# A change to a kernel

A Trainium2 kernel in raw Bass. Each change is traced through the code before it is run; then its result is given, and at the end why.

## The inputs

From the reference program:

~~~python
kernel_name = 'mk_flamingo_gated_d2_seqx_r8_b63ef2'
~~~

The reference program's inputs, by name, type and shape:

~~~text
x: float32 [8, 256, 256]
ctx_2048: float32 [8, 64, 256]
g_xattn: float32 [2]
g_ffn: float32 [2]
L0_xattn_Wq: float32 [256, 256]
L0_xattn_Wg: float32 [256, 256]
L0_xattn_bg: float32 [256]
L0_xattn_Wkv: float32 [512, 256]
L0_xattn_Wo: float32 [256, 256]
L0_ffn_router_w: float32 [8, 256]
L0_ffn_w_gate: float32 [8, 256, 176]
L0_ffn_w_up: float32 [8, 256, 176]
L0_ffn_w_down: float32 [8, 176, 256]
L0_ffn_sw_gate: float32 [256, 704]
L0_ffn_sw_up: float32 [256, 704]
L0_ffn_sw_down: float32 [704, 256]
L0_ffn_shared_gate_w: float32 [256]
L1_xattn_Wq: float32 [256, 256]
L1_xattn_bq: float32 [256]
L1_xattn_Wkv: float32 [256, 512]
L1_xattn_bkv: float32 [512]
L1_xattn_Wp: float32 [256, 256]
L1_xattn_bp: float32 [256]
L1_ffn_router_w: float32 [16, 256]
L1_ffn_gate_w: float32 [16, 176, 256]
L1_ffn_up_w: float32 [16, 176, 256]
L1_ffn_down_w: float32 [16, 256, 176]
L1_ffn_shared_gate_w: float32 [704, 256]
L1_ffn_shared_up_w: float32 [704, 256]
L1_ffn_shared_down_w: float32 [256, 704]
L1_ffn_se_gate_w: float32 [1, 256]
~~~

## The kernel

This version passes the check below. Parts that the changes do not touch are left out, as marked.

~~~python
from contextlib import ExitStack
import concourse.bass as bass
from concourse import mybir
F32 = mybir.dt.float32
F16 = mybir.dt.float16
I32 = mybir.dt.int32
U32 = mybir.dt.uint32
ACT = mybir.ActivationFunctionType
ALU = mybir.AluOpType
AX = mybir.AxisListType.X
P = 128
D = 256
# ... lines 13 to 22 left out
        self.sem, self.start = sem, start
def gated_flamingo(nc, a, out, stage=99):
    T = a["x"].shape[0]
    NT = T // P
# ... lines 27 to 39 left out
    E = (a["gu0"].shape[0], a["gu1"].shape[0])
    TOPK = (2, 4)
    NG = tuple(((T * TOPK[l] + E[l] * (P - 1)) // P + 1) // 2 for l in range(2))
# ... lines 43 to 45 left out
    with ExitStack() as ctx:
# ... lines 47 to 51 left out
        x_sb = sb("x_sb", [P, NT, D])
# ... lines 53 to 64 left out
        rw = [sb(f"rw{l}", [P, 2, C, E[l] + 1], F16) for l in range(2)]
# ... lines 66 to 80 left out
        xnf = sb("xnf", [P, NT, D])
        Kpad = xnf[:, :, :].rearrange("p t d -> p (t d)").bitcast(F16).rearrange("p (h k) -> p h k", h=HEADS)
# ... lines 83 to 89 left out
        nmr = sb("nmr", [P, NT])
# ... lines 91 to 93 left out
        mv = sb("mv", [P, NT, 2])
# ... lines 95 to 97 left out
        rstd = sb("rstd", [P, NT])
# ... lines 99 to 127 left out
        experts_ready = [sem(f"experts_ready{l}") for l in range(2)]
# ... lines 129 to 143 left out
        def at_least(eng, s, base, n):
            if isinstance(base, int) and base + n <= 0:
                return
            assert isinstance(base, int) or n > 0, "a wait on a register's value has to be positive"
            if isinstance(s, Count):
                s, n = s.sem, n + s.start
            if isinstance(base, int):
                if base + n > 0:
                    eng.wait_ge(s, base + n)
            else:
                eng.wait_ge(s, base + n)
        def meet(eng, n):
            eng.drain().then_inc(phase, 1)
            eng.wait_ge(phase, 3 * n)
        w0f, w1f, ctxf = reg32[:, 0:2560], reg32[:, 2560:4608], reg32[:, 4608:5632]
        rwf = [reg32[:, 5632:5632 + C * 9], reg32[:, 5664:5664 + C * 17]]
        def inside(base, s, lo, hi):
            return not isinstance(base, int) or lo <= base + s < hi
        def bc(ap, n):
            return ap.unsqueeze(len(ap.shape)).broadcast_to(list(ap.shape) + [n])
        kv_ps = sem("kv_ps"); kv_parts = sem("kv_parts"); kv_k = sem("kv_k"); kv_kh = sem("kv_kh")
        kv_kl = sem("kv_kl"); sum_ps = sem("sum_ps"); sum_f = sem("sum_f"); sum_hi = sem("sum_hi")
        nm_ready = sem("nm_ready")
        a_xn = sem("a_xn"); a_xT = sem("a_xT"); a_xh = sem("a_xh"); a_xl = sem("a_xl"); a_qg = sem("a_qg")
        a_act = sem("a_act"); a_phi = sem("a_phi"); a_phih = sem("a_phih"); a_phil = sem("a_phil")
        a_nd = sem("a_nd"); a_og = sem("a_og"); a_ogT = sem("a_ogT"); a_ogh = sem("a_ogh")
        a_ogl = sem("a_ogl"); a_out = sem("a_out"); a_x = sem("a_x")
        la_e, la_r, la_phi, la_att, la_og = (low32[:, i] for i in range(5))
        la_t = (low32[:, 5], low32[:, 6])
        la_z = sm[:, 0:2, :]
        la_x = [(wkh[:, 2 * u], wkh[:, 2 * u + 1]) for u in range(2)]
        la_ph, la_pl, la_oh, la_ol = (wkh[:, 4 + i] for i in range(4))
        z_eps = sb("z_eps", [P, 1])
        def stats(*tiles):
            nc.vector.drain()
            for n, t in enumerate(tiles):
                nc.vector.bn_stats(bst[:, n, :], x_sb[:, t, :])
            nc.vector.drain()
            for n, t in enumerate(tiles):
                nc.vector.bn_aggr(mv[:, t, :], bst[:, n, :])
        def stats_end(n):
            nc.vector.drain()
            nc.vector.tensor_scalar(ve[:, :], mv[:, :, 1], LN_EPS, None, ALU.add).then_inc(stats_ready, 1)
        def mm3(out_, lhs, rhs, more=False, begun=False):
            for c in range(C):
                for n, (i, j) in enumerate(HL):
                    last = nc.tensor.matmul(out_, lhs(i, c), rhs(j, c), start=(c == 0 and n == 0 and not begun),
                                            stop=(c == C - 1 and n == 2 and not more))
            return last
        KSH = SFULL + 1
        BLK = T // 512
        def both(name, *first):
            s = sem(name)
            return Count(s, 0), Count(s, first[0])
        r_xn = both("r_xn", NT // 2)
        r_xT = both("r_xT", NT // 2)
        r_xh = both("r_xh", NT // 2)
# ... lines 201 to 206 stand in the diff
        r_sel = both("r_sel", 1)
        r_count = both("r_count", 1)
        r_slots = both("r_slots", 1)
        s_gu = both("s_gu", BLK * KSH)
        s_silu = both("s_silu", BLK * KSH)
        s_h = both("s_h", BLK * KSH)
        s_hh = both("s_hh", BLK * KSH)
        s_hl = both("s_hl", BLK * KSH)
        s_d = both("s_d", BLK * KSH)
        s_accr = both("s_accr", BLK)
        e_xT = both("e_xT", NG[0])
        e_xh = both("e_xh", NG[0])
        e_xl = both("e_xl", NG[0])
        e_gu = both("e_gu", NG[0])
        e_silu = both("e_silu", NG[0])
        e_h = both("e_h", NG[0])
        e_hT = both("e_hT", NG[0])
        e_hh = both("e_hh", NG[0])
        e_hl = both("e_hl", NG[0])
        e_d = both("e_d", NG[0])
        e_y = both("e_y", NG[0])
        e_ld = list(zip(*(both(f"e_ld{u}", 16 * (NG[0] // 2)) for u in range(2))))
        e_st = list(zip(*(both(f"e_st{u}", 16 * (NG[0] // 2)) for u in range(2))))
        RING = (4, 2)
        c_ld = list(zip(*(both(f"c_ld{r}", 16 * TOPK[0] * NT // RING[0]) for r in range(RING[0]))))
        c_used = both("c_used", NT)
        scattered = both("scattered", 16 * NT * TOPK[0])
        def route_pe(pe, l):
            n = E[l] + 1
# ... lines 236 to 241 stand in the diff
                            last = nc.tensor.transpose(PS[:, j % 2, c * TB + i * P:c * TB + (i + 1) * P],
                                                       xnf[:, 2 * j + i, c * P:(c + 1) * P], idf[:, :])
                    last.then_inc(r_xT[l].sem, 1)
                if j >= 1:
                    at_least(pe, r_xl[l], 0, j)
                    at_least(pe, r_lgc[l], 0, j - 2)
                    for i in range(2):
                        t = 2 * (j - 1) + i
                        last = mm3(PS[:, 2 + (j - 1) % 2, i * n:(i + 1) * n], lambda i, c: xnT[:, i, c, t * P:(t + 1) * P],
                                   lambda j, c: rw[l][:, j, c, :])
                    last.then_inc(r_lg[l].sem, 1)
            at_least(pe, r_sel[l], 0, 1)
            cnt = PS[:, 0, 0:(NT + 1) * E[l]]
            nc.tensor.matmul(cnt, tri[:, :], selm[:, :, 0:E[l]], start=True, stop=False, skip_group_check=True)
            for t in range(NT):
                last = nc.tensor.matmul(PS[:, 0, (t + 1) * E[l]:(NT + 1) * E[l]], ones_h[:, :],
                                        selm[:, t:t + 1, 0:E[l]].broadcast_to([P, NT - t, E[l]]),
                                        start=False, stop=(t == NT - 1), skip_group_check=True)
            last.then_inc(r_count[l].sem, 1)
            meet(pe, 3 + 4 * l)
        def route_act(act, l):
            act.wait_ge(rstd_ready, 2 + 2 * l)
# ... lines 264 to 273 stand in the diff
                                         PS[:, (j - 1) % 2, :].rearrange("p (c n) -> p c n", c=C), ACT.Copy).then_inc(r_xh[l].sem, 1)
            at_least(act, r_shift[l], 0, 1)
            nc.scalar.activation(ex[:, :, 0:E[l]], ex[:, :, 0:E[l]], ACT.Exp)
            nc.scalar.activation(sm[:, 1, :], lg[:, :, E[l]], ACT.Exp, scale=-1.0).then_inc(r_exp[l].sem, 1)
            meet(act, 3 + 4 * l)
        def route_dve(dve, l):
            n, k_ = E[l], TOPK[l]
# ... lines 281 to 287 stand in the diff
                                            xnT[:, 0, :, j * TB:(j + 1) * TB], ALU.subtract).then_inc(r_xl[l].sem, 1)
                if j >= 1:
                    at_least(dve, r_lg[l], 0, j)
                    nc.vector.tensor_scalar(lg[:, 2 * j - 2:2 * j, 0:n + 1],
                                            PS[:, 2 + (j - 1) % 2, 0:2 * (n + 1)].rearrange("p (i e) -> p i e", i=2),
                                            1 / SW, None, ALU.mult).then_inc(r_lgc[l].sem, 1)
            dve.drain()
            L = lg[:, :, 0:n]
            flat = wk1[:, :, :].rearrange("p a b -> p (a b)")
            M = NT * n
            hot = flat[:, 0:k_ * M].rearrange("p (k t e) -> p k t e", k=k_, e=n)
            left = flat[:, 1024:1024 + M].rearrange("p (t e) -> p t e", e=n)
            tied = flat[:, 1536:1536 + M].rearrange("p (t e) -> p t e", e=n)
            prod = flat[:, 1024:1024 + k_ * M].rearrange("p (k t e) -> p k t e", k=k_, e=n)
            for k in range(k_):
                src = L if k == 0 else left
                nc.vector.tensor_reduce(sm[:, 0, :], src, AX, ALU.max)
                dve.drain()
                if k == 0:
                    nc.vector.tensor_tensor(ex[:, :, 0:n], L, bc(sm[:, 0, :], n), ALU.subtract).then_inc(r_shift[l].sem, 1)
                nc.vector.tensor_tensor(tied, src, bc(sm[:, 0, :], n), ALU.is_equal)
                dve.drain()
                nc.vector.tensor_tensor(tied, tied, order[:, 0:n].unsqueeze(1).broadcast_to([P, NT, n]), ALU.mult)
                dve.drain()
                nc.vector.tensor_reduce(sm[:, 8, :], tied, AX, ALU.max)
                dve.drain()
                nc.vector.tensor_tensor(hot[:, k], tied, bc(sm[:, 8, :], n), ALU.is_equal)
                dve.drain()
                nc.vector.scalar_tensor_tensor(left, hot[:, k], -3e38, src, ALU.mult, ALU.add)
                dve.drain()
            nc.vector.tensor_scalar(selm[:, 0:NT, 0:n], left, -1.5e38, None, ALU.is_lt).then_inc(r_sel[l].sem, 1)
            at_least(dve, r_exp[l], 0, 1)
            dve.drain()
            for k in range(k_):
                nc.vector.tensor_tensor(prod[:, k], hot[:, k], ex[:, :, 0:n], ALU.mult)
            dve.drain()
            nc.vector.tensor_reduce(wsel[:, 0:k_, :], prod, AX, ALU.add)
            dve.drain()
            if l == 0:
                nc.vector.tensor_tensor(sm[:, 2, :], wsel[:, 0, :], wsel[:, 1, :], ALU.add)
            else:
                nc.vector.tensor_reduce(sm[:, 2, :], ex[:, :, 0:n], AX, ALU.add)
            nc.vector.tensor_scalar(sm[:, 1, :], sm[:, 1, :], 1.0, None, ALU.add)
            dve.drain()
            nc.vector.reciprocal(sm[:, 2, :], sm[:, 2, :])
            nc.vector.reciprocal(sm[:, 1, :], sm[:, 1, :])
            dve.drain()
            for k in range(k_):
                nc.vector.scalar_tensor_tensor(wsel[:, k, :], wsel[:, k, :], tgw[:, 2 + l:3 + l], sm[:, 2, :],
# ... lines 337 to 385 left out
        def ffn_pool(pl, l):
            at_least(pl, r_slots[l], 0, 1)
            pl.wait_ge(zeroed[l], 16)
            for t in range(NT):
                for k in range(TOPK[l]):
                    nc.gpsimd.indirect_dma_start(xs[l][:, :], bass.IndirectOffsetOnAxis(ap=slotu[:, k, t:t + 1], axis=0),
                                                 xnf[:, t, :], None).then_inc(scattered[l].sem, 16)
            for u in range(2):
                at_least(pl, e_st[l][u], 0, 16 * (NG[l] // 2))
            for t in range(NT):
                r = t % RING[l]
                at_least(pl, c_used[l], 0, t + 1 - RING[l])
# ... lines 398 to 401 left out
        HALF = BLK // 2 * KSH
        def halves(half, fn):
            for s in range(half * HALF, (half + 1) * HALF + 1):
                fn(s, s < (half + 1) * HALF, s > half * HALF)
        def ffn_pe(pe, l):
# ... lines 407 to 429 left out
            pe.wait_ge(experts_ready[l], 1)
# ... lines 431 to 439 left out
            def experts(base, s):
                j = slice(2 * (base + s), 2 * (base + s) + 2) if isinstance(base, int) else bass.ds(base * 2 + 2 * s, 2)
                return nc.values_load_multi_w_load_instructions(
                    texp[0:1, j], [mybir.EngineType.PE], min_val=0, max_val=E[l] - 1,
                    skip_runtime_bounds_check_because="the table's entries are clamped to E - 1 where it is written")[1]
# ... lines 445 to 460 left out
                            last = nc.tensor.transpose(PS[0:EC, 6, (2 * n + c) * P:(2 * n + c + 1) * P],
                                                       wk1[:, 3 - u, n * EI + c * EC:n * EI + (c + 1) * EC], idf[:, :])
                    last.then_inc(e_hT[l].sem, 1)
                if inside(base, s, 2, NG[l] + 2):
                    e = experts(base, s - 2)
                    at_least(pe, e_y[l], base, s - 2)
                    for n in range(2):
                        last = mm3(PS[:, 7, n * D:(n + 1) * D],
                                   lambda i, c: wkh[0:EC, 4 + 2 * u + i, (2 * n + c) * P:(2 * n + c + 1) * P],
                                   lambda h, c: DN[l][:, bass.ds(e[n], 1), h, c, :].rearrange("p o n -> p (o n)"))
                    last.then_inc(e_d[l].sem, 1)
            transposes(0, 0)
            steps(pe, NG[l] + 2, 2, 4, 3, group)
            pe.drain().then_inc(experts_used, 1)
            at_least(pe, e_y[l], 0, NG[l])
            halves(1, shared_step)
            pe.drain().then_inc(shared_used, 1)
            meet(pe, 4 + 4 * l)
        def ffn_act(act, l):
            def shared_step(s, front, back):
                if front:
                    u, k = s % 2, s % KSH
                    r = P if k < SFULL else SREM
                    at_least(act, s_gu[l], 0, s + 1)
                    at_least(act, s_h[l], 0, s - 1)
                    nc.scalar.activation(wk1[0:r, u, :], PS[0:r, 2 * u, :], ACT.Silu, scale=1 / SW).then_inc(s_silu[l].sem, 1)
                    at_least(act, s_h[l], 0, s + 1)
                    at_least(act, s_d[l], 0, s - 1)
                    nc.scalar.activation(wkh[0:r, u, :], wk1[0:r, 2 + u, :], ACT.Copy).then_inc(s_hh[l].sem, 1)
            halves(0, shared_step)
            def high_x(base, s):
                at_least(act, e_xT[l], base, s + 1)
                nc.scalar.activation(wkh[:, 2 * (s % 2), :], PS[:, 4 + s % 2, :], ACT.Copy).then_inc(e_xh[l].sem, 1)
            def group(base, s):
                u = s % 2
                if inside(base, s, 0, NG[l] - 1):
                    high_x(base, s + 1)
                if inside(base, s, 0, NG[l]):
                    at_least(act, e_gu[l], base, s + 1)
                    at_least(act, e_h[l], base, s - 1)
                    nc.scalar.activation(wk1[:, u, 0:EG].rearrange("p (n i) -> p n i", n=2), PS[:, 2 * u:2 * u + 2, 0:EI],
                                         ACT.Silu, scale=1 / SW).then_inc(e_silu[l].sem, 1)
                if inside(base, s, 1, NG[l] + 1):
                    at_least(act, e_hT[l], base, s)
                    nc.scalar.activation(wkh[0:EC, 6 - 2 * u, :], PS[0:EC, 6, :], ACT.Copy).then_inc(e_hh[l].sem, 1)
            high_x(0, 0)
            steps(act, NG[l] + 1, 2, 4, 2, group)
            halves(1, shared_step)
            meet(act, 4 + 4 * l)
        def ffn_dve(dve, l):
            def shared_out(b):
                at_least(dve, s_d[l], 0, (b + 1) * KSH)
                for i in range(4):
                    t = 4 * b + i
                    last = nc.vector.scalar_tensor_tensor(x_sb[:, t, :], PS[:, 4 + i, 0:D], sgate[:, t:t + 1], x_sb[:, t, :],
                                                          ALU.mult, ALU.add)
                last.then_inc(s_accr[l].sem, 1)
            def combine(t):
                r = t % RING[l]
                at_least(dve, c_ld[l][r], 0, 16 * TOPK[l] * (t // RING[l] + 1))
                for k in range(TOPK[l]):
                    dve.drain()
                    last = nc.vector.scalar_tensor_tensor(x_sb[:, t, :], xg[:, r * TOPK[l] + k, :], wsel[:, k, t:t + 1],
                                                          x_sb[:, t, :], ALU.mult, ALU.add)
                last.then_inc(c_used[l].sem, 1)
            def shared_step(s, front, back):
                u, k, b = s % 2, s % KSH, s // KSH
                if front:
                    r = P if k < SFULL else SREM
                    at_least(dve, s_silu[l], 0, s + 1)
                    at_least(dve, s_hh[l], 0, s - 1)
                    up = PS[0:r, 2 * u + 1, :] if k < SFULL else PS[SREM:2 * SREM, 2 * u, :]
                    nc.vector.scalar_tensor_tensor(wk1[0:r, 2 + u, :], up, 1 / SW, wk1[0:r, u, :],
                                                   ALU.mult, ALU.mult).then_inc(s_h[l].sem, 1)
                    at_least(dve, s_hh[l], 0, s + 1)
                    at_least(dve, s_d[l], 0, s - 1)
                    nc.vector.tensor_tensor(wkh[0:r, 2 + u, :], wk1[0:r, 2 + u, :], wkh[0:r, u, :],
                                            ALU.subtract).then_inc(s_hl[l].sem, 1)
                if back and k == 0:
# ... lines 540 to 552 stand in the diff
                nc.vector.tensor_tensor(wkh[:, 2 * (s % 2) + 1, :], PS[:, 4 + s % 2, :], wkh[:, 2 * (s % 2), :],
                                        ALU.subtract).then_inc(e_xl[l].sem, 1)
            def group(base, s):
                u = s % 2
                if inside(base, s, 0, NG[l] - 1):
                    low_x(base, s + 1)
                if inside(base, s, 0, NG[l]):
                    at_least(dve, e_silu[l], base, s + 1)
                    nc.vector.scalar_tensor_tensor(wk1[:, 2 + u, 0:EG].rearrange("p (n i) -> p n i", n=2),
                                                   PS[:, 2 * u:2 * u + 2, EI:EG], 1 / SW,
                                                   wk1[:, u, 0:EG].rearrange("p (n i) -> p n i", n=2),
                                                   ALU.mult, ALU.mult).then_inc(e_h[l].sem, 1)
                if inside(base, s, 1, NG[l] + 1):
                    at_least(dve, e_hh[l], base, s)
                    nc.vector.tensor_tensor(wkh[0:EC, 7 - 2 * u, :], PS[0:EC, 6, :], wkh[0:EC, 6 - 2 * u, :],
                                            ALU.subtract).then_inc(e_hl[l].sem, 1)
                if inside(base, s, 2, NG[l] + 2):
                    at_least(dve, e_d[l], base, s - 1)
                    at_least(dve, e_st[l][u], base * 8, 16 * ((s - 2) // 2))
                    nc.vector.tensor_copy(xg[:, 4 + 2 * u:6 + 2 * u, :].rearrange("p n d -> p (n d)"), PS[:, 7, :])\
                        .then_inc(e_y[l].sem, 1)
# ... lines 574 to 585 stand in the diff
        q_xn = sem("q_xn"); q_xT = sem("q_xT"); q_xh = sem("q_xh"); q_xl = sem("q_xl"); q_ps = sem("q_ps")
        q_int = sem("q_int"); q_T = sem("q_T"); q_ready = sem("q_ready")
        h_qk = sem("h_qk"); h_max = sem("h_max"); h_exp = sem("h_exp"); h_int = sem("h_int"); h_pT = sem("h_pT")
        h_pc = sem("h_pc"); h_pv = sem("h_pv")
        o_norm = sem("o_norm"); o_T = sem("o_T"); o_hi = sem("o_hi"); o_lo = sem("o_lo"); o_y = sem("o_y"); o_x = sem("o_x")
        PAIRS = HEADS // 2
        NQ = NT * PAIRS
        q_row = xn32[:, 0:D]
        q_f = xn32[:, D:2 * D]
        q_t = xn32[:, 2 * D:3 * D]
        o_n = xn32[:, 3 * D:4 * D]
        q_hl = xn32[:, 4 * D:5 * D].bitcast(F16).rearrange("p (h n) -> p h n", h=2)
        o_hl = xn32[:, 5 * D:6 * D].bitcast(F16).rearrange("p (h n) -> p h n", h=2)
        q_i = xn32[:, 6 * D:7 * D].bitcast(F16)
        q_iT = [xn32[:, (7 + u) * D:(8 + u) * D].bitcast(F16).rearrange("p (g n) -> p g n", g=4) for u in range(2)]
        small = xn32[:, 9 * D:10 * D].rearrange("p (a h) -> p a h", h=HEADS)
        q_s = [small[:, 2 + u] for u in range(2)]
        q_ns = [small[:, 4 + u] for u in range(2)]
        o_sum = [small[:, 6 + u] for u in range(2)]
        h_mx = [small[:, 8 + u, 0:2] for u in range(2)]
        h_nb = [small[:, 10 + u, 0:2] for u in range(2)]
        h_e = [wk1[:, 2 * u:2 * u + 2] for u in range(2)]
        h_p = [wkh[:, 2 * u:2 * u + 2] for u in range(2)]
        h_T = [wkh[:, 4 + 2 * u:6 + 2 * u] for u in range(2)]
        def attn1_keys_pe(pe):
            for m in range(C):
                last = mm3(PS[:, 6 + m, :], lambda i, c: wa1[:, i, c, 2 * D + m * P:2 * D + (m + 1) * P],
                           lambda j, c: ctxT[:, j, c, :])
            last.then_inc(p_v, 1)
            for t in range(KT):
                mm3(PS[:, t, 0:D], lambda i, c: ctxT[:, i, c, t * P:(t + 1) * P],
                    lambda j, c: wa1[:, j, c, D:2 * D]).then_inc(p_k, 1)
            pe.wait_ge(p_vq, 1)
            for m in range(C):
                for t in range(KT):
                    last = nc.tensor.transpose(PS[:, 6 + m, :].bitcast(F16)[:, t * P:(t + 1) * P],
                                               wkh[:, m, t * P:(t + 1) * P], idh[:, :])
            last.then_inc(p_vT, 1)
            for t in range(KT):
                pe.wait_ge(p_kq, t + 1)
                if t >= 2:
                    pe.wait_ge(p_kd, t - 1)
                for g in range(4):
                    last = nc.tensor.transpose(PS[:, 4 + t % 2, :].bitcast(F16)[:, g * P:(g + 1) * P],
                                               wkh[:, 4 + t, g * P:(g + 1) * P], idh[:, :])
                last.then_inc(p_kT, 1)
        def attn1_keys_act(act):
            act.wait_ge(p_vT, 1)
            for m in range(C):
# ... lines 635 to 647 left out
        def quantise(dve, x_, y_, s_, r_, n, scale=1.0):
# ... lines 649 to 651 left out
            nc.vector.tensor_scalar(s_, s_, scale / 127.0, 1e-8, ALU.mult, ALU.max)
# ... lines 653 to 655 left out
            if scale != 1.0:
                nc.vector.tensor_scalar(r_, r_, scale, None, ALU.mult)
# ... lines 658 to 660 left out
        def attn1_keys_dve(dve):
# ... lines 662 to 677 left out
            for t in range(KT):
# ... lines 679 to 692 left out
                nc.vector.tensor_tensor(kk[:, :, 1, :], k3, kk[:, :, 0, :], ALU.subtract).then_inc(p_kq, 1)
# ... lines 694 to 798 left out
        def attn1_act(act):
# ... lines 800 to 809 left out
            def exponentials(base, s):
# ... lines 811 to 814 left out
                for h in range(2):
                    head = 2 * pair + h
                    last = nc.scalar.activation(h_e[u][:, h, :], PS[:, 2 * u + h, :], ACT.Exp, bias=h_nb[u][:, h:h + 1],
                                                scale=q_s[v][:, head:head + 1], accum_out=o_sum[v][:, head:head + 1])
# ... lines 819 to 825 left out
            def output_high(tb, ts):
                at_least(act, o_T, tb, ts + 1)
                at_least(act, o_y, tb, ts)
                for c in range(C):
                    last = nc.scalar.activation(o_hl[:, 0, c * P:(c + 1) * P], PS[:, 7, c * P:(c + 1) * P], ACT.Copy,
                                                scale=sv[:, c:c + 1])
# ... lines 832 to 849 left out
        def attn1_dve(dve):
# ... lines 851 to 853 left out
            def queries(tb, ts):
                at_least(dve, q_xT, tb, ts)
                nc.vector.tensor_scalar(q_row, row_of(tb, ts, x_sb), row_of(tb, ts, mv)[:, 0:1],
                                        row_of(tb, ts, rstd)[:, 0:1] if not isinstance(tb, int) else rstd[:, tb + ts:tb + ts + 1],
                                        ALU.subtract, ALU.mult).then_inc(q_xn, 1)
            def queries_low(tb, ts):
                at_least(dve, q_xh, tb, ts + 1)
                at_least(dve, q_ps, tb, ts)
                nc.vector.tensor_tensor(q_hl[:, 1, :], PS[:, 7, 0:D], q_hl[:, 0, :], ALU.subtract).then_inc(q_xl, 1)
# ... lines 863 to 899 left out
            def output_low(tb, ts):
                at_least(dve, o_hi, tb, ts + 1)
                at_least(dve, o_y, tb, ts)
                for c in range(C):
                    last = nc.vector.scalar_tensor_tensor(o_hl[:, 1, c * P:(c + 1) * P], PS[:, 7, c * P:(c + 1) * P],
                                                          sv[:, c:c + 1], o_hl[:, 0, c * P:(c + 1) * P],
                                                          ALU.mult, ALU.subtract)
                last.then_inc(o_lo, 1)
            def update(tb, ts):
                at_least(dve, o_y, tb, ts + 1)
                xt = row_of(tb, ts, x_sb)
# ... lines 911 to 918 left out
                nc.vector.tensor_copy(row_of(tb, ts, mv), mv1[:, :])
# ... lines 920 to 946 left out
        def _(sp):
# ... lines 948 to 951 left out
            sp.dma_start(x_sb[:, :, :], a["x"].rearrange("(t p) d -> p t d", p=P)).then_inc(ld_x, 16)
# ... lines 953 to 963 left out
            if stage >= 3:
# ... lines 965 to 972 left out
            def load_layer(l, r0):
                g = a[f"sgu{l}"].rearrange("(c p) n -> p c n", c=C)
                for n in range(4):
                    load(n, (r0, 0), g[:, n // 2:n // 2 + 1, (n % 2) * (SG // 2):(n % 2 + 1) * (SG // 2)], SG // 2)
                d = a[f"sdn{l}"][0:SFULL * P, :].rearrange("(c p) n -> p c n", p=P)
                load(0, (r0, 1), d[:, 0:2, :], 2 * D)
                load(1, (r0, 1), d[:, 2:4, :], 2 * D)
                load(2, (r0, 1), d[:, 4:5, :], D)
                load(3, (r0, 1), a[f"sdn{l}"][SFULL * P:, :].unsqueeze(1), D, SREM)
                def two_experts(base, s):
                    for k in range(2):
                        e = base * 2 + 2 * s + k if isinstance(base, int) else bass.ds(base * 2 + (2 * s + k), 1)
                        ge = a[f"gu{l}"][e] if isinstance(base, int) else a[f"gu{l}"][e, :, :].rearrange("o h n -> (o h) n")
                        de = a[f"dn{l}"][e] if isinstance(base, int) else a[f"dn{l}"][e, :, :].rearrange("o h n -> (o h) n")
                        load(2 * k, (base, r0 + 2 + s), ge.rearrange("(c p) n -> p c n", c=C), 2 * EG)
                        load(2 * k + 1, (base, r0 + 2 + s), de.rearrange("(c p) n -> p c n", c=2), 2 * D, EC)
                steps(sp, E[l] // 2, 1, 0, 0, two_experts)
            if stage >= 3:
                load_layer(0, 0)
                ffn_dma(sp, 0)
            if stage >= 6:
                load_layer(1, 2 + E[0] // 2)
                ffn_dma(sp, 1)
                for t in range(NT):
                    at_least(sp, c_used[1], 0, t + 1)
                    sp.dma_start(out.rearrange("(t p) d -> t p d", p=P)[t], x_sb[:, t, :]).then_inc(out_done, 16)
                sp.wait_ge(out_done, 16 * NT)
            else:
                sp.wait_ge(phase, 3 * {0: 1, 1: 2, 2: 3, 3: 4, 4: 6, 5: 7}[stage])
                sp.dma_start(out.rearrange("(t p) d -> p t d", p=P), x_sb[:, :, :]).then_inc(out_done, 16)
                sp.wait_ge(out_done, 16)
        def split_on_pool(pl, slot, seen, cols, hi, lo, rows=P):
            pl.wait_ge(stg_loaded[slot], seen)
            w = stg[0:rows, slot, 0:cols]
            s = swb[0:rows, 0:1].broadcast_to([rows, cols])
            nc.gpsimd.tensor_tensor(hi, w, s, ALU.mult)
            nc.gpsimd.tensor_tensor(w, w, s, ALU.mult)
            pl.drain()
            return nc.gpsimd.tensor_tensor(lo, w, hi, ALU.subtract).then_inc(stg_split[slot], 1)
        def split_layer(pl, l, r0):
            if l == 1:
                pl.wait_ge(shared_used, 1)
            for n in range(4):
                cols = slice((n % 2) * (SG // 2), (n % 2 + 1) * (SG // 2))
                split_on_pool(pl, n, 16 * (r0 + 1), SG // 2, sgu[:, 0, n // 2, cols], sgu[:, 1, n // 2, cols])
            for n in range(2):
                split_on_pool(pl, n, 16 * (r0 + 2), 2 * D, sdn[:, 0, 2 * n:2 * n + 2, :].rearrange("p c n -> p (c n)"),
                              sdn[:, 1, 2 * n:2 * n + 2, :].rearrange("p c n -> p (c n)"))
            split_on_pool(pl, 2, 16 * (r0 + 2), D, sdn[:, 0, 4, :], sdn[:, 1, 4, :])
            split_on_pool(pl, 3, 16 * (r0 + 2), D, sdn[0:SREM, 0, 5, :], sdn[0:SREM, 1, 5, :], SREM)
# ... lines 1023 to 1035 stand in the diff
            nc.gpsimd.memset(swb[:, :], SW)
            nc.gpsimd.memset(mhalf[:, :], -0.5)
            nc.gpsimd.memset(idf[:, :], 0.0)
            nc.gpsimd.memset(ones_h[:, :], 1.0)
            nc.gpsimd.memset(headmask[:, :], 1.0)
            nc.gpsimd.memset(lower[:, :, :], 1.0)
            nc.gpsimd.memset(selm[:, :, :], 0.0)
            nc.gpsimd.iota(texp[:, :], pattern=[[1, max(NS)]], base=0, channel_multiplier=0)
            pl.drain()
            nc.gpsimd.affine_select(out=idf[:, :], in_=idf[:, :], compare_op=ALU.not_equal, fill=1.0, base=0,
                                    pattern=[[-1, P]], channel_multiplier=1)
            nc.gpsimd.affine_select(out=tri[:, :], in_=ones_h[:, :], compare_op=ALU.is_gt, fill=0.0, base=0,
                                    pattern=[[1, P]], channel_multiplier=-1)
            hm = headmask[:, :].rearrange("p (b d) -> p b d", d=HD)
            nc.gpsimd.affine_select(out=hm, in_=hm, compare_op=ALU.is_ge, fill=0.0, base=0,
                                    pattern=[[-HD, P // HD], [0, HD]], channel_multiplier=1)
            nc.gpsimd.affine_select(out=lower[:, :, :], in_=lower[:, :, :], compare_op=ALU.is_gt, fill=0.0, base=0,
                                    pattern=[[1, 16], [-1, 16]], channel_multiplier=0)
            nc.gpsimd.tensor_copy(tileno[:, :], texp[:, :])
            for e in range(16):
                nc.gpsimd.memset(order[:, e:e + 1], float(16 - e))
            pl.drain()
            nc.gpsimd.affine_select(out=hm, in_=hm, compare_op=ALU.is_ge, fill=0.0, base=HD - 1,
                                    pattern=[[HD, P // HD], [0, HD]], channel_multiplier=-1)
            nc.gpsimd.tensor_copy(idh[:, :], idf[:, :])
            pl.drain().then_inc(const_ready, 1)
            for n in range(1 if stage < 2 else 2 if stage < 4 else 3 if stage < 5 else 4):
                if n == 1 and stage >= 3:
                    split_layer(pl, 0, 0)
                if n == 2:
                    ffn_pool(pl, 0)
                if n == 3 and stage >= 6:
# ... lines 1068 to 1073 stand in the diff
                ffn_pool(pl, 1)
        @block.scalar
        def _(act):
            act.wait_ge(ld_ctx, 16)
            nc.scalar.activation(ctxT[:, 0].rearrange("p c n -> p (c n)"), ctxf, ACT.Copy).then_inc(hi_done, 1)
            act.wait_ge(ld_w0, 16)
            nc.scalar.activation(wa0[:, 0].rearrange("p c n -> p (c n)"), w0f, ACT.Copy, scale=SW).then_inc(hi_done, 1)
            act.wait_ge(ld_w1, 16)
            nc.scalar.activation(wa1[:, 0].rearrange("p c n -> p (c n)"), w1f, ACT.Copy, scale=SW).then_inc(hi_done, 1)
            act.wait_ge(ld_rw, 32)
            for l in range(2):
                nc.scalar.activation(rw[l][:, 0].rearrange("p c n -> p (c n)"), rwf[l], ACT.Copy, scale=SW).then_inc(hi_done, 1)
            act.wait_ge(ld_small, 112)
            nc.scalar.activation(tg[:, :], g4[:, :], ACT.Tanh).then_inc(tg_ready, 1)
            for t in range(KT + 1):
                u = t % 2
                if t < KT:
                    act.wait_ge(kv_ps, t + 1)
                    if t >= 2:
                        act.wait_ge(sum_ps, t - 1)
                    nc.scalar.activation(wk1[:, 2 * u, 0:D], PS[:, u, 0:D], ACT.Exp, scale=1 / SW)
                    nc.scalar.activation(wk1[:, 2 * u, D:2 * D], PS[:, u, 0:D], ACT.Relu, scale=1 / SW)
                    nc.scalar.activation(wkh[:, 2 * u, 0:D], PS[:, u, D:2 * D], ACT.Copy, scale=1 / SW).then_inc(kv_parts, 1)
                    act.wait_ge(kv_k, t + 1)
                    nc.scalar.activation(wkh[:, 2 * u + 1, 0:D], wk1[:, 2 * u + 1, 0:D], ACT.Copy).then_inc(kv_kh, 1)
                for b in (2 * t - 2, 2 * t - 1) if t >= 1 else ():
                    act.wait_ge(sum_f, b + 1)
                    nc.scalar.activation(KV[:, 0, b].rearrange("p m k e -> p (m k e)"), la_t[b % 2],
                                         ACT.Copy).then_inc(sum_hi, 1)
            meet(act, 1)
            if stage >= 1:
                act.wait_ge(nm_ready, 1)
                def normalise(base, s):
                    at_least(act, a_xT, base, s - 1)
                    for i in range(2):
                        if isinstance(base, int):
                            t = 2 * (base + s) + i
                            xt, r, m = x_sb[:, t, :], rstd[:, t:t + 1], nmr[:, t:t + 1]
                        else:
                            t = bass.ds(base * 2 + (2 * s + i), 1)
                            xt, r, m = x_sb[:, t, :].rearrange("p o d -> p (o d)"), rstd[:, t], nmr[:, t]
                        last = nc.scalar.activation(xnf[:, 2 * (s % 2) + i, :], xt, ACT.Identity, bias=m, scale=r)
                    last.then_inc(a_xn, 1)
                def high_x(base, s):
                    at_least(act, a_xT, base, s + 1)
                    nc.scalar.activation(la_x[s % 2][0], PS[:, 0, :], ACT.Copy).then_inc(a_xh, 1)
                def batch(base, s):
                    if inside(base, s, 0, NB - 1):
                        high_x(base, s + 1)
                    if inside(base, s, 0, NB - 2):
                        normalise(base, s + 2)
# ... lines 1125 to 1128 left out
                    if inside(base, s, 0, NB):
                        at_least(act, a_qg, base, s + 1)
                        at_least(act, a_phi, base, s)
                        nc.scalar.activation(la_e, PS[:, 1, :], ACT.Exp, scale=1 / SW)
                        nc.scalar.activation(la_r, PS[:, 1, :], ACT.Relu, scale=1 / SW)
                        at_least(act, a_og, base, s - 1)
                        nc.scalar.activation(la_t[s % 2], PS[:, 2, :], ACT.Tanh, scale=0.5 / SW).then_inc(a_act, 1)
# ... lines 1136 to 1138 left out
                normalise(0, 0)
                normalise(0, 1)
# ... lines 1141 to 1143 left out
            if stage >= 2:
                route_act(act, 0)
            if stage >= 3:
                ffn_act(act, 0)
            if stage >= 4:
                attn1_act(act)
            if stage >= 5:
                route_act(act, 1)
            if stage >= 6:
                ffn_act(act, 1)
        @block.vector
        def _(dve):
            nc.vector.memset(z_eps[:, :], Z_EPS)
            dve.wait_ge(hi_done, 1)
            nc.vector.tensor_tensor(ctxT[:, 1].rearrange("p c n -> p (c n)"), ctxf,
                                    ctxT[:, 0].rearrange("p c n -> p (c n)"), ALU.subtract).then_inc(lo_done, 1)
            for n, (w, f) in enumerate(((wa0, w0f), (wa1, w1f), (rw[0], rwf[0]), (rw[1], rwf[1]))):
                dve.wait_ge(hi_done, n + 2)
                nc.vector.scalar_tensor_tensor(w[:, 1].rearrange("p c n -> p (c n)"), f, SW,
                                               w[:, 0].rearrange("p c n -> p (c n)"), ALU.mult, ALU.subtract)\
# ... lines 1164 to 1170 left out
            nc.vector.tensor_tensor(bgh[:, 1, :], bg[:, :], bgh[:, 0, :], ALU.subtract)
# ... lines 1172 to 1175 left out
            def keys_halves(t):
# ... lines 1177 to 1180 left out
                nc.vector.scalar_tensor_tensor(wkh[:, 2 * u, D:2 * D], PS[:, u, D:2 * D], 1 / SW, wkh[:, 2 * u, 0:D],
                                               ALU.mult, ALU.subtract)
                dve.wait_ge(kv_kh, t + 1)
                nc.vector.tensor_tensor(wkh[:, 2 * u + 1, D:2 * D], wk1[:, 2 * u + 1, 0:D], wkh[:, 2 * u + 1, 0:D],
                                        ALU.subtract).then_inc(kv_kl, 1)
            def sums(t):
                dve.wait_ge(sum_ps, t + 1)
                for b in (2 * t, 2 * t + 1):
# ... lines 1189 to 1192 left out
                    nc.vector.tensor_tensor(KV[:, 1, b].rearrange("p m k e -> p (m k e)"), la_t[b % 2],
                                            KV[:, 0, b].rearrange("p m k e -> p (m k e)"), ALU.subtract)
            for t in range(KT):
                keys_halves(t)
                dve.wait_ge(ld_x, 16)
                stats(*range(NT // KT * t, NT // KT * (t + 1)))
# ... lines 1199 to 1203 left out
            if stage >= 1:
                dve.wait_ge(rstd_ready, 1)
                nc.vector.scalar_tensor_tensor(nmr[:, :], mv[:, :, 0], -1.0, rstd[:, :], ALU.mult, ALU.mult)\
                    .then_inc(nm_ready, 1)
                def low_x(base, s):
                    at_least(dve, a_xh, base, s + 1)
                    nc.vector.tensor_tensor(la_x[s % 2][1], PS[:, 0, :], la_x[s % 2][0], ALU.subtract).then_inc(a_xl, 1)
                def batch(base, s):
# ... lines 1212 to 1226 left out
                    if inside(base, s, 2, NB + 2):
                        at_least(dve, a_ogh, base, s - 1)
                        nc.vector.tensor_tensor(la_ol, PS[:, 5, :], la_oh, ALU.subtract).then_inc(a_ogl, 1)
                    if inside(base, s, 0, NB):
# ... lines 1231 to 1235 left out
                        nc.vector.tensor_tensor(la_pl, la_phi, la_ph, ALU.subtract).then_inc(a_phil, 1)
                    if inside(base, s, 2, NB + 2):
                        at_least(dve, a_out, base, s - 1)
                        t = 2 * (s - 2)
                        xt = x_sb[:, t:t + 2, :].rearrange("p t d -> p (t d)")
                        nc.vector.scalar_tensor_tensor(xt, PS[:, 6, :], tg[:, 0:1], xt, ALU.mult, ALU.add).then_inc(a_x, 1)
                        stats(t, t + 1)
# ... lines 1243 to 1246 left out
            if stage >= 2:
                route_dve(dve, 0)
            if stage >= 3:
                ffn_dve(dve, 0)
            if stage >= 4:
                attn1_dve(dve)
            if stage >= 5:
                route_dve(dve, 1)
            if stage >= 6:
                ffn_dve(dve, 1)
        @block.tensor
        def _(pe):
# ... lines 1259 to 1286 left out
            if stage >= 1:
                def tokens(base, s):
                    at_least(pe, a_xn, base, s + 1)
                    at_least(pe, a_xl, base, s)
                    for i in range(2):
                        for c in range(C):
                            last = nc.tensor.transpose(PS[:, 0, c * TB + i * P:c * TB + (i + 1) * P],
                                                       xnf[:, 2 * (s % 2) + i, c * P:(c + 1) * P], idf[:, :])
# ... lines 1295 to 1349 left out
            if stage >= 2:
                route_pe(pe, 0)
            if stage >= 3:
                ffn_pe(pe, 0)
            if stage >= 4:
                attn1_pe(pe)
            if stage >= 5:
                route_pe(pe, 1)
            if stage >= 6:
# ... lines 1359 to 1399 left out
~~~

## The check

Each version is built for the chip and then run in the instruction-level simulator with its race detector on. The run must end, and the outputs must be finite and agree with the reference within bounds. A version can fail by a data race, a semaphore race, a deadlock, NaN or inf, wrong values, a read of memory that it has not written, or a refusal by the build. The simulator fills memory that was never written with NaN and refuses most reads of bytes that still belong to an earlier tile.

## Change 1, to the kernel above

~~~diff
--- before.py
+++ after.py
@@ -201,6 +201,7 @@
         r_xl = both("r_xl", NT // 2)
         r_lg = both("r_lg", NT // 2)
         r_lgc = both("r_lgc", NT // 2)
+        r_xd = both("r_xd", NT // 2)
         r_nm = both("r_nm", 1)
         r_shift = both("r_shift", 1)
         r_exp = both("r_exp", 1)
@@ -236,6 +237,7 @@
             for j in range(NT // 2 + 1):
                 if j < NT // 2:
                     at_least(pe, r_xn[l], 0, j + 1)
+                    at_least(pe, r_xd[l], 0, j + 1)
                     at_least(pe, r_xl[l], 0, j - 1)
                     for c in range(C):
                         for i in range(2):
@@ -264,10 +266,9 @@
             at_least(act, r_nm[l], 0, 1)
             for j in range(NT // 2 + 1):
                 if j < NT // 2:
-                    for t in (2 * j, 2 * j + 1):
-                        last = nc.scalar.activation(xnf[:, t, :], x_sb[:, t, :], ACT.Identity, bias=nmr[:, t:t + 1],
-                                                    scale=rstd[:, t:t + 1])
-                    last.then_inc(r_xn[l].sem, 1)
+                    t = 2 * j
+                    nc.scalar.activation(xnf[:, t, :], x_sb[:, t, :], ACT.Identity, bias=nmr[:, t:t + 1],
+                                         scale=rstd[:, t:t + 1]).then_inc(r_xn[l].sem, 1)
                 if j >= 1:
                     at_least(act, r_xT[l], 0, j)
                     nc.scalar.activation(xnT[:, 0, :, (j - 1) * TB:j * TB],
@@ -281,7 +282,13 @@
             dve.wait_ge(rstd_ready, 2 + 2 * l)
             nc.vector.scalar_tensor_tensor(nmr[:, :], mv[:, :, 0], -1.0, rstd[:, :], ALU.mult, ALU.mult)\
                 .then_inc(r_nm[l].sem, 1)
+            def normalise(t):
+                nc.vector.tensor_scalar(xnf[:, t, :], x_sb[:, t, :], mv[:, t, 0:1], rstd[:, t:t + 1],
+                                        ALU.subtract, ALU.mult).then_inc(r_xd[l].sem, 1)
+            normalise(1)
             for j in range(NT // 2 + 1):
+                if j + 1 < NT // 2:
+                    normalise(2 * j + 3)
                 if j < NT // 2:
                     at_least(dve, r_xh[l], 0, j + 1)
                     nc.vector.tensor_tensor(xnT[:, 1, :, j * TB:(j + 1) * TB], PS[:, j % 2, :].rearrange("p (c n) -> p c n", c=C),
@@ -540,13 +547,11 @@
                     shared_out(b - 1)
                 if front and s > HALF:
                     i = s - HALF - 1
-                    if l == 0:
-                        for t in range(2 * i, min(2 * i + 2, NT)):
-                            combine(t)
-                        if i in (2, 4, 6):
-                            stats(*range(2 * i - 4, 2 * i))
-                    else:
-                        combine(i)
+                    before, now = (min(NT, 8 * j // 5) if l == 0 else max(0, j - 1) for j in (max(i - 1, 0), i))
+                    for t in range(before, now):
+                        combine(t)
+                        if l == 0 and t % 4 == 3 and t < NT - 4:
+                            stats(*range(t - 3, t + 1))
             halves(0, shared_step)
             def low_x(base, s):
                 at_least(dve, e_xh[l], base, s + 1)
@@ -574,12 +579,11 @@
             low_x(0, 0)
             steps(dve, NG[l] + 2, 2, 4, 3, group)
             halves(1, shared_step)
+            for t in range(NT if l == 0 else HALF - 2, NT):
+                combine(t)
             if l == 0:
                 stats(*range(NT - 4, NT))
                 stats_end(2)
-            else:
-                for t in range(HALF - 1, NT):
-                    combine(t)
             meet(dve, 4 + 4 * l)
         p_v = sem("p_v"); p_vq = sem("p_vq"); p_vT = sem("p_vT"); p_vd = sem("p_vd"); p_k = sem("p_k")
         p_kq = sem("p_kq"); p_kT = sem("p_kT"); p_kd = sem("p_kd"); p_zero = sem("p_zero")
@@ -1023,13 +1027,16 @@
             pl.drain().then_inc(shared_ready[l], 1)
             if l == 1:
                 pl.wait_ge(experts_used, 1)
-            for e in range(E[l]):
+            split_experts(pl, l, r0, 0, E[l] - 2 if l == 0 else E[l])
+        def split_experts(pl, l, r0, first, end):
+            for e in range(first, end):
                 k, seen = e % 2, 16 * (r0 + 3 + e // 2)
                 split_on_pool(pl, 2 * k, seen, 2 * EG, GU[l][:, e, 0].rearrange("p c n -> p (c n)"),
                               GU[l][:, e, 1].rearrange("p c n -> p (c n)"))
                 split_on_pool(pl, 2 * k + 1, seen, 2 * D, DN[l][:, e, 0].rearrange("p c n -> p (c n)"),
                               DN[l][:, e, 1].rearrange("p c n -> p (c n)"), EC)
-            pl.drain().then_inc(experts_ready[l], 1)
+            if end == E[l]:
+                pl.drain().then_inc(experts_ready[l], 1)
         @block.gpsimd
         def _(pl):
             nc.gpsimd.memset(zero[:, :], 0.0).then_inc(const_ready, 1)
@@ -1068,6 +1075,8 @@
                     split_layer(pl, 1, 2 + E[0] // 2)
                 pl.wait_ge(stats_ready, n + 1)
                 nc.gpsimd.tensor_tensor(rstd[:, :], ve[:, :], mhalf[:, :], ALU.pow).then_inc(rstd_ready, 1)
+                if n == 1 and stage >= 3:
+                    split_experts(pl, 0, 0, E[0] - 2, E[0])
             if stage == 3:
                 ffn_pool(pl, 0)
             if stage >= 6:
~~~

### Trace

1. The hunks in order.
 - Hunk 1 adds a counter pair `r_xd`, with offset `NT // 2` for layer 1.
 - Hunk 2 (`route_pe`) adds a PE wait on `r_xd` before the transposes of pair j.
 - Hunk 3 (`route_act`): ACT normalises only tile 2j into `xnf`.
 - Hunk 4 (`route_dve`): DVE normalises the odd tiles into `xnf`, reading `x_sb`, `mv`, `rstd`.
 - Hunk 5 (`shared_step` of `ffn_dve`) gives a new schedule of `combine(t)` and `stats`, touching `x_sb`, `xg`, `c_ld`, `c_used`, `bst`, `mv`.
 - Hunk 6 changes the tail after `halves(1, shared_step)`.
 - Hunk 7 separates `split_experts` from `split_layer`, touching `stg`, `GU`, `DN`, `experts_ready`.
 - Hunk 8 splits the last two layer 0 experts after the second `rstd`.

2. Constants. `load_layer` takes `d[:, 0:2]`, `d[:, 2:4]`, `d[:, 4:5]` of `SFULL * P` rows, so SFULL = 5 and KSH = 6. The old stats groups (0-3, 4-7, 8-11, then NT-4..NT-1) give NT = 16, so T = 2048, BLK = 4, HALF = 12. `rwf` widths C*9 and C*17 give E = (8, 16).

3. Hunks 1, 2 and 4, counts. `normalise(1)`, then tiles 2j+3 for j = 0..6, that is 3, 5, ..., 15: eight increments, equal to `NT // 2`. PE at j = 0 waits for 1, supplied by tile 1; at j = 3 for 4, supplied by tile 7, issued at DVE j = 2; at j = 7 for 8, supplied by tile 15 at DVE j = 6. Each is issued before DVE waits on `r_xh` of the next pair. No cycle. The layer 1 base of 8 matches.

4. Hunk 4, operands. `tensor_scalar` reads `x_sb` with fp32 [P, 1] scalars `mv[:, t, 0:1]` and `rstd[:, t:t + 1]`; the Trainium skill's Vector scalars page asks that two pointer scalars share a dtype, which holds. Are the bytes ready? `dve.wait_ge(rstd_ready, 2 + 2 * l)` follows the Pool pow that waited for `stats_ready`, and `stats_end` drains before that increment. Does ACT still get `nmr`? Yes, `r_nm` is unchanged. The late readers of `xnf` are the scatters, behind `r_slots`; the DVE program has many `dve.drain()` between the normalises and the end of routing. Much of the earlier use of `xnf` as `Kpad` lies in left-out lines. The counts of this route change close on printed lines.

5. Hunk 3. ACT's single activation increments `r_xn` once per j, as before. PE waits for both counters, so both tiles of `2 * j + i` are covered.

6. Hunks 7 and 8. Layer 0 splits experts 0..5 in `split_layer`, then 6, 7 after `rstd`. `end == E[l]` holds only in the second call, so `experts_ready[0]` gets one increment; layer 1 calls with 0..16 and also gets one. `seen` for e = 6 is 16 * (0 + 3 + 3), as before. Can Pool block? It waits at `stats_ready` 2, produced by DVE in the first attention, which does not wait for these experts; PE reads `experts_ready` later. `ffn_pool(pl, 0)` comes at n = 2, after the splits. Closed, except that the aliases of `GU` are left out.

7. Hunk 5, layer 0. `halves(1)` runs s = 12..24; `front` is true for s < 24, so i = s - 13 runs 0..10. `8 * j // 5` gives 0, 1, 3, 4, 6, 8, 9, 11, 12, 14, 16. Thus i = 1 does tile 0; i = 5 (s = 18) does 6, 7; i = 10 (s = 23) does 14, 15. All 16 are combined. Stats of 0-3 occur at i = 3, 4-7 at i = 5, 8-11 at i = 8 (s = 21).

8. Are those stats after the shared output? `shared_out(b - 1)` runs at back steps with k == 0: s = 18 gives b = 2 (tiles 8-11), s = 24 gives b = 3 (tiles 12-15). Stats of 8-11 at s = 21 come after s = 18, with a drain at the start of `stats`. Stats of 12-15 come in the tail. Values are complete.

9. Does `shared_out` read a tile that a combine has just written? At s = 23 the last DVE instruction is `combine(15)` with k = 1, writing `x_sb[:, 15, :]`. `dve.drain()` stands before each k, so the tile 14 writes and the k = 0 write are drained, but nothing drains the final one. At s = 24 `front` is false, so DVE executes only `at_least(dve, s_d[l], 0, (b + 1) * KSH)` and the four `scalar_tensor_tensor` of `shared_out(3)`. The fourth reads and writes `x_sb[:, 15, :]`.

10. Can the `s_d` wait supply the order? It asks for 24. The matmuls of s = 23 need `s_hl` of s = 23, which DVE increments in the front part of s = 23, before the combines. PE's 24th increment can therefore occur before `combine(15)` completes. `c_used` is incremented by `combine(15)`, but DVE never waits on it. No chain leads from the last combine back to DVE.

11. How did the old order avoid this? Old layer 0 finished at i = 7 (s = 20); steps 21..23 then held `s_h` increments followed by waits on `s_hh`, which ACT raises after `s_h`. Old i = 4 (s = 17) combined 8, 9 before `shared_out(2)`, but s = 18 has a front part with that same `s_h` to `s_hh` round trip before it. Step s = 24 has none. The Vector page of the Trainium skill states that the automatic pipeline flush does not make a same-engine read-after-write safe without a semaphore; it says one intervening op cleared its measured cases, and three stand here, so silicon may give right data. The access pair is nevertheless ordered by no drain and no semaphore.

12. Hunks 5 and 6, layer 1. `max(0, j - 1)` gives 0, 0, 1, ..., 9 at j = 10. Combined in the loop: tiles 0..8. The tail starts at `HALF - 2` = 10, so tile 9 is never combined. `c_used[1]` ends at 15 above its base, while SP at t = 15 waits for 16. That wait never ends.

13. The omission also loosens the ring. Layer 1 has RING 2: the gathers of tiles 9 and 11 share slot 1. The gather for 11 needs `c_used` 10, reached by `combine(10)`, which waited on `c_ld` of slot 0 only. Nothing printed waits on slot 1's `c_ld` for gather 9 before gather 11 writes the same `xg` bytes. The Trainium skill's DMA page says two DMAs are not ordered by sharing a queue. Gather 9's rows are overwritten without being combined, ahead of SP's final stall.

14. Weighing. The certain stall of step 12 comes at the very end of layer 1. The unordered write and read of `x_sb[:, 15, :]` occurs in layer 0, in every schedule, before the stall. With the race detector on, the forecast is a data race reported first; a detector that accepted that pair would leave the deadlock.

Verdict before the run: it fails with a data race (chance of passing: 2 in 100).

### Result

The version failed with a data race.

~~~text
RaceCondition: Single-core race (core 0)
READ(sb_x_sb) without proper synchronization with prior op WRITE(sb_x_sb) which is DVE instruction #438, but this READ is only synchronized with DVE instructions through #437.
Prior Instruction I-3267 : DVE TensorScalarPtr out=[dt.float32@sb_x_sb_set+3840:[[4096, 128], [1, 256]]] in=[dt.float32@sb_wa0_set+1792:[[2560, 128], [1, 256]], dt.float32@sb_wsel_set+31:[[64, 128], [1, 1]], dt.float32@sb_x_sb_set+3840:[[4096, 128], [1, 256]]] op0=AluOpType.mult reverse0=False op1=AluOpType.add reverse1=False apply_transpose=False is_tensor_scalar_addr=False is_scalar_tensor_tensor=True is_tensor_tensor_scan=False negate_second_output=False  update:S[c_used]++1
Current Instruction I-3272 : DVE TensorScalarPtr out=[dt.float32@sb_x_sb_set+3840:[[4096, 128], [1, 256]]] in=[dt.float32@PS_set+3584:[[4096, 128], [1, 256]], dt.float32@sb_sgate_set+15:[[16, 128], [1, 1]], dt.float32@sb_x_sb_set+3840:[[4096, 128], [1, 256]]] op0=AluOpType.mult reverse0=False op1=AluOpType.add reverse1=False apply_transpose=False is_tensor_scalar_addr=False is_scalar_tensor_tensor=True is_tensor_tensor_scan=False negate_second_output=False  update:S[s_accr]++1
~~~

## Trying a fix

Steps 9 and 10 found this fault. I-3267 is `combine(15)` with `k` = 1: x_sb+3840 is 15 * 256 and wsel+31 is 16 + 15. I-3272 is `shared_out(3)` with `i` = 3: PS+3584 is bank 7. `shared_out` needs a drain; step 12's lost tile 9 needs a tail from `HALF - 3`.

~~~diff
--- before.py
+++ after.py
@@ -518,4 +518,5 @@
             def shared_out(b):
                 at_least(dve, s_d[l], 0, (b + 1) * KSH)
+                dve.drain()
                 for i in range(4):
                     t = 4 * b + i
@@ -580,5 +581,5 @@
             steps(dve, NG[l] + 2, 2, 4, 3, group)
             halves(1, shared_step)
-            for t in range(NT if l == 0 else HALF - 2, NT):
+            for t in range(NT if l == 0 else HALF - 3, NT):
                 combine(t)
             if l == 0:
~~~

The drain completes DVE instruction #438 before `shared_out(3)` touches `x_sb`, in both layers. With `HALF - 3` = 9, layer 1 combines tiles 0 to 8 in the loop and 9 to 15 in the tail: sixteen `c_used` increments, and each ring slot is consumed before its next gather. This DVE drain waits on no semaphore, so it adds no cycle. The remaining risk is a second fault resting on left-out lines, such as aliases of `GU` or `xnf`. Chance of passing: 90 in 100.

The patched version passed the check.

The run confirms that the two hunks together pass in the simulator; neither was tested alone, and the patched version was not run on a chip. The drain cures the race. It stands in every `shared_out` call, though the printed fault needs it only at `shared_out(3)` of layer 0. "in both layers" is loose: instruction #438 belongs to layer 0. The new schedule is kept.

## Why change 1 failed

The deciding rule is the one that the message and step 11 apply: program order on DVE does not by itself make a read-after-write safe. In the passing kernel the last combines of layer 0's loop stood at s = 20, and the `s_h` to `s_hh` round trips of steps 21 to 23 came before `shared_out(3)`. With three instructions between the pair, harm on a chip is unclear (not run).

The second fault, seen in the trace, has its own rule: a wait for a total needs every increment, so each layer's tail has to start where its loop ends.

The trace in hindsight. The forecast was right. Steps 9 and 10 decided it; they named the exact pair.

Step 12's second fault recounts: layer 1 gives 15 increments against a wait for 16. The patched version starts the tail at 9, so it has neither this nor the ring overwrite of step 13. No run showed either fault, since the first race stopped the simulation, and step 13 rests partly on gather lines left out. Step 4's `Kpad` use and step 6's aliases of `GU` also lay in left-out lines; the pass settles them for the simulator only.

To carry over. When read-modify-write work on one buffer is moved later in a software pipeline, check that the last moved write still meets a drain or a semaphore round trip before the next same-engine access to the same bytes, especially in the final step, where the front part and its waits are skipped. Recount a loop's last index against the start of its tail for each layer.
